# A change to a kernel

A Trainium2 kernel in raw Bass. Each change is traced through the code before it is run; then its result is given, and at the end why.

## The inputs

From the reference program:

~~~python
kernel_name = 'mk_gps_d1_gnn_r8_4f17bc'
~~~

The reference program's inputs, by name, type and shape:

~~~text
x: float32 [1250, 1024]
src: int32 [21250]
dst: int32 [21250]
L0_gnn_W: float32 [1024, 1024]
L0_gnn_b: float32 [1024]
L0_mix_Wq: float32 [1024, 1024]
L0_mix_bq: float32 [1024]
L0_mix_Wk: float32 [1024, 1024]
L0_mix_bk: float32 [1024]
L0_mix_Wv: float32 [1024, 1024]
L0_mix_bv: float32 [1024]
L0_mix_Wo: float32 [1024, 1024]
L0_mix_bo: float32 [1024]
L0_ffn_norm1_w: float32 [1024]
L0_ffn_norm2_w: float32 [1024]
L0_ffn_qkv_w: float32 [3072, 1024]
L0_ffn_qkv_b: float32 [3072]
L0_ffn_out_w: float32 [1024, 1024]
L0_ffn_out_b: float32 [1024]
L0_ffn_gate_w: float32 [8, 1024]
L0_ffn_w1: float32 [8, 256, 1024]
L0_ffn_b1: float32 [8, 256]
L0_ffn_w2: float32 [8, 256, 1024]
L0_ffn_b2: float32 [8, 256]
L0_ffn_w3: float32 [8, 1024, 256]
L0_ffn_b3: float32 [8, 1024]
~~~

## The kernel

This version passes the check below. Parts that the changes do not touch are left out, as marked.

~~~python
import numpy as np
import concourse.bass as bass
from concourse import mybir
from contextlib import ExitStack
F32 = mybir.dt.float32
F32R = mybir.dt.float32r
F16 = mybir.dt.float16
I32 = mybir.dt.int32
ALU = mybir.AluOpType
ACT = mybir.ActivationFunctionType
AX = mybir.AxisListType
N = 1250
D = 1024
TT, TP = 10, 125
KT = D // 128
# ... lines 16 to 19 left out
CH_N = [(0, 512), (512, 512), (1024, 226)]
CH_D = [(0, 512), (512, 512)]
# ... lines 22 to 26 left out
def build(nc, io):
    ctx = ExitStack()
    with ctx:
# ... lines 30 to 53 left out
        for signal, like in (("hi", "lo"), ("e", "m"), ("st1", "st0"), ("slab1", "slab0"), ("sh", "split"), ("rr1", "rr0"), ("rr2", "rr0"), ("rr3", "rr0"),
                             ("rh", "res"), ("in1", "in0"), ("tv", "tr"), ("nb", "tr"), ("rt", "tr"), ("nh", "tr"), ("ms", "sq"),
                             ("rsd", "sq"), ("rmsr", "sq"), ("ag", "var"), ("sd", "var"), ("rc", "var")):
            per_phase[signal] = per_phase[like]
        def before(name):
            ph, _, signal = name.partition("_")
# ... lines 60 to 65 left out
        def sem(name):
            name = before(name)[0]
            if name not in sems:
                sems[name] = ctx.enter_context(nc.semaphore(name))
            return sems[name]
        base = nc.sbuf_base + (-nc.sbuf_base) % 32
        A0 = base
# ... lines 73 to 75 left out
        W0 = RAW0 + 8192
        C0 = W0 + 16384
        cpos = [C0]
        def at(name, shape, dt, off):
            return nc.alloc_sbuf_tensor_at(name, shape, dt, offset=off, align_bytes=16)
        def const(name, cols, dt=F32):
# ... lines 82 to 88 left out
        def scratch(name, rows, cols, dt=F32):
# ... lines 90 to 92 left out
        PS = ctx.enter_context(nc.psum_tensor("products", [128, 2, 1536], F32))
        PX = ctx.enter_context(nc.psum_tensor("small_products", [128, 2, 512], F32))
        T1 = at("work1", [128, 1024], F32, W0)
        T2 = at("work2", [128, 1024], F32, W0 + 4096)
        HI = at("stage_hi", [128, 1024], F32R, W0 + 8192)
        LO = at("stage_lo", [128, 1024], F32R, W0 + 12288)
# ... lines 99 to 104 left out
        b1 = const("b1_col", 16)
        b2 = const("b2_col", 16)
        n1w = const("norm1_col", KT)
        n2w = const("norm2_col", KT)
        stat6 = const("stat6", 12)
        mv = const("mean_var", 2)
        rstd = const("rstd", 1)
        mean_all = const("x1_mean", TT)
        rstd_all = const("x1_rstd", TT)
        dis = const("deg_inv_sqrt", TT)
        zr = const("z_recip", 2)
        small = const("small", 8)
# ... lines 117 to 121 left out
        wk = weights("wk", KT * D, B0)
        wg = weights("wg", KT * D, A0)
        kres = pair("k_resident", TT * D, B0)
        m1T = pair("m1T", KT * D, A0)
        wo = weights("wo", KT * D, B0)
        m3 = pair("m3", KT * D, A0 + 0)
# ... lines 128 to 130 left out
        rT = pair("rT", KT * N, A0)
        wv2 = weights("wv2", KT * D, B0)
        wo2 = weights("wo2", KT * D, A0)
        zT = pair("zT", KT * N, B0)
# ... lines 135 to 147 left out
        ACC = scratch("acc_rows", N, D, F32)
        X1 = scratch("x1_rows", N, D, F32)
        RT = scratch_pair("r_cols", D, N)
# ... lines 151 to 153 left out
        XY = scratch("xy_rows", N, D, F32)
# ... lines 155 to 157 left out
        V, S, P, SP, TE = nc.vector, nc.scalar, nc.gpsimd, nc.sync, nc.tensor
        def wait(eng, name, value):
            if isinstance(value, int) and value <= 0:
                return
            eng.wait_ge(sem(name), before(name)[1] + value)
        def apart(eng):
            eng.sem_inc(sem("apart"), 1)
# ... lines 165 to 173 left out
        def product(out, lhs, rhs, kts, kp, m, chunks, rw, lw=None, last=True, come=None):
            lw = lw or m
# ... lines 176 to 182 stand in the diff
                            end = kt == kts - 1 and l is lhs[1] and last
                            ins = TE.matmul(out[0:m, off:off + n], l[0:kp, kt * lw:kt * lw + m],
                                            r[0:kp, kt * rw + off:kt * rw + off + n], start=first, stop=end)
                        first = False
            return ins
        ends = {}
# ... lines 189 to 195 left out
        ends["q"] = stage_ends("q", 8, 3)
        ends["k"] = stage_ends("k", 10, 2)
        ends["h"] = stage_ends("h", 10, 2)
        ends["m1"] = [("m1_mm", 8), ("m1_lo", 16)]
        ends["m2"] = stage_ends("m2", 8, 2)
        ends["m3"] = [("m3_mm", 8), ("m3_lo", 16), ("ks_col", 1)]
# ... lines 202 to 208 stand in the diff
        ends["op"] = [("op_mm", 10), ("op_rt", 10), ("op_st", 160)]
        ends["gate"] = [("gate_ct", TT), ("gate_st", 16)]
        ends["ex"] = [("ex_mm", 32), ("ex_lo", 48), ("ex_st0", 32 * 24), ("ex_st1", 32 * 24)]
        def copy_words(eng, out, in_):
            ap = [v.bitcast(F32) if v.dtype == F32R else v for v in (out, in_)]
            return eng.dma_start(ap[0], ap[1])
        def ln_store(sp, t):
            wait(sp, "ln_lo", t + 1)
            for part, buf in ((0, HI), (1, LO)):
                copy_words(sp, XN[part][t * TP:(t + 1) * TP, :], buf[0:TP, :]).then_inc(sem("ln_st"), 16)
# ... lines 219 to 223 left out
        def fetch_raw(eng, ph, src, dst, pieces):
            per = pieces // 4
# ... lines 226 to 229 left out
        def store_tile_pair(sp, dst, t, name):
            for part, buf in ((0, HI), (1, LO)):
                copy_words(sp, dst[part].rearrange("(k p) c -> p k c", p=128)[:, :, t * TP:(t + 1) * TP],
                             buf[:, 0:KT * TP].rearrange("p (k c) -> p k c", k=KT)).then_inc(sem(name), 16)
        def row_stream(sp, ph, load, rows_in, rows_out, first=None):
# ... lines 235 to 257 left out
                wait(sp, ph + "_v", 2 * (TT - 1) + (c + 1))
                sums(TT - 1, c)
# ... lines 260 to 271 stand in the diff
        edge_row = at("edge_row", [128, EC], I32, SA)
        edge_pair = at("edge_pair", [128, EC, 2], F32, SA + 704)
# ... lines 274 to 317 left out
        lg = at("logits", [128, 8], F32, A0 + 50112)
        m8 = at("top8", [128, 8], F32, A0 + 50144)
        top_i = at("top_index", [128, 8], mybir.dt.uint32, A0 + 50176)
        top_f = at("top_index_f", [128, 8], F32, A0 + 50208)
        eight = at("expert_number", [128, 8], F32, A0 + 54608)
        mask = at("mask", [128, 8], F32, A0 + 50240)
# ... lines 324 to 329 stand in the diff
        assert A0 + 131072 + 33024 + 4096 <= RAW0
        NT = 2 * TT
        GROUPS = {"c": (8, 10), "b": (4, 8), "a": (0, 4)}
# ... lines 333 to 336 left out
        def group_read(g, b):
            k0, k1 = GROUPS[g]
            v = PS[0:TP, b, 1250:1500] if g == "c" else PX[0:TP, "ab".index(g), 0:4 * TP]
            return v.rearrange("p (k c) -> p k c", k=k1 - k0)
        def pT_part(pb, part, g, j):
            k0, k1 = GROUPS[g]
# ... lines 343 to 345 left out
        def _(sp):
            def load_slab_raw(ph, src, s, b):
                copy_words(sp, RAW[:, b, :], src[s].rearrange("p k m -> p (k m)")).then_inc(sem(f"{ph}_raw{b}"), 16)
# ... lines 349 to 353 left out
            def stream(ph, n, load, store, chunks, used="_mm", ahead=None, late=None):
                per = len(chunks)
                def store_slab(s, b):
                    for c in range(per):
                        q = per * b + c
                        wait(sp, ph + "_lo", s * per + c + 1)
# ... lines 360 to 447 left out
            def mix_first():
                copy_words(sp, bias_a[0:TP, :], io["bo"].partition_broadcast(TP)).then_inc(sem("o_bias"), 16)
                wait(sp, "scattered", 16 * EC)
                copy_words(sp, sorted_e[:, :, :].rearrange("p c e -> p (c e)"),
                           SORTED.rearrange("(p c) e -> p (c e)", p=128)).then_inc(sem("sorted_in"), 16)
                for t in (0, 1):
# ... lines 454 to 478 stand in the diff
                   lambda: fetch_raw(sp, "v", io["Wv2"], wv2, 8))
            copy_words(sp, bias_a[0:TP, :], io["bv2"].partition_broadcast(TP)).then_inc(sem("v2_bias"), 16)
            def store_v(s, c, h):
                for part, buf in ((0, HI), (1, LO)):
                    dst = VR.rearrange("t (h e d) -> t h e d", h=HEADS, e=2)[bass.ds(s * TP, TP), 8 * c:8 * c + 8, part, :]
# ... lines 484 to 487 left out
            def load_head(h, b):
                for part in (0, 1):
                    half = slice(64 * part, 64 * part + 64)
                    copy_words(sp, q_st[b][half, :], QK[part][bass.ds(h * HD, HD), :]).then_inc(sem(f"head{b}"), 16)
                    for dup in (0, 1):
                        copy_words(sp, k_st[b][part][64 * dup:64 * dup + 64, :],
                                     QK[part][bass.ds(h * HD + D, HD), :]).then_inc(sem(f"head{b}"), 16)
# ... lines 495 to 513 left out
                    store_out(HEADS - 2 + b, b, g)
            enter(sp, "att")
# ... lines 516 to 532 stand in the diff
            load_slab_raw("ex", io["W12"], 0, 0)
            wait(sp, "gate_ct", TT)
            copy_words(sp, CTS, combT[0:EXPERTS, :]).then_inc(sem("gate_st"), 16)
# ... lines 536 to 575 left out
        def _(pool):
# ... lines 577 to 592 left out
                                ALU.subtract).then_inc(sem("k_res"), 1)
# ... lines 594 to 626 left out
            P.tensor_tensor(L[0][1][:, 0:1024], RAW[:, 0, :], L[0][0][:, 0:1024].bitcast(F32),
                            ALU.subtract).then_inc(sem("gate_split"), 1)
            enter(pool, "gate")
            for r in rounds(pool, EXPERTS):
                for j in range(2):
                    for b in (0, 1):
                        wait(pool, f"ex_raw{b}", 32 * r + 16 * j + 16)
                        wait(pool, "ex_mm", 4 * r + 2 * j + b - 1)
# ... lines 635 to 637 left out
                        P.tensor_tensor(L[b][1][:, 0:1024], RAW[:, b, :], L[b][0][:, 0:1024].bitcast(F32),
                                        ALU.subtract).then_inc(sem("ex_split"), 1)
# ... lines 640 to 642 left out
        def _(pe):
            def slabs(ph, n, slab_unit, kts, kp, m, rhs, rw, chunks, per_ev, ev, split, prev=None, come=None):
                for r in rounds(pe, n // 2):
                    for b in (0, 1):
                        if split:
                            wait(pe, ph + "_split", 2 * r + b + 1)
                        else:
                            wait(pe, f"{ph}_slab{b}", slab_unit * r + slab_unit)
                        wait(pe, ph + ev, per_ev * (2 * r + b - 1))
                        start = isinstance(r, int)
                        if prev and start:
                            wait(pe, prev[0], prev[1] - (1 - b) * prev[2])
# ... lines 655 to 660 stand in the diff
                wait(pe, ph + "_tv", t)
                for f in range(KT):
                    ins = TE.transpose(PX[:, f // 4, (f % 4) * TP:(f % 4) * TP + TP],
                                       src[0:TP, f * 128:f * 128 + 128], ident[0:TP, 0:TP])
                ins.then_inc(sem(ph + "_tr"), 1)
# ... lines 666 to 668 left out
            slabs("q", 8, 0, KT, 128, 128, xnT, N, CH_N, 3, "_psf", True)
            wait(pe, "edges", 48)
            wait(pe, "sort_tile_n", 1)
# ... lines 672 to 679 stand in the diff
            for off, n in CH_D:
                for kt in range(TT):
                    for part in (0, 1):
                        ins = TE.matmul(PS[:, 0, off:off + n], ones_r[0:TP, :], kres[part][0:TP, kt * D + off:kt * D + off + n],
                                        start=kt == 0 and part == 0, stop=kt == TT - 1 and part == 1)
# ... lines 685 to 696 stand in the diff
                for b in (0, 1):
                    wait(pe, f"mix_slab{b}", 32 * r + 32)
                    wait(pe, "mix_v", 2 * (2 * r + b - 1))
                    for kt in range(KT):
# ... lines 701 to 703 left out
                    product(PS[:, b, :], L[b], m3, KT, 128, TP, CH_D, D).then_inc(sem("mix_mm"), 1)
# ... lines 705 to 716 left out
            for i in range(TT):
                for j in range(TT):
                    ins = TE.matmul(PX[0:TP, 0, 2 * i:2 * i + 2], counts[0:TP, j, i * TP:i * TP + TP],
                                    ones2[0:TP, :], start=j == 0, stop=j == TT - 1)
# ... lines 721 to 738 stand in the diff
                if j % TT == 0:
                    wait(pe, f"head{hb}", 112 * r + 112 * (j // NT + 1))
# ... lines 741 to 747 left out
            def transpose_probs(r, j, g):
                n, b = r * NT + j, j % 2
                k0, k1 = GROUPS[g]
# ... lines 751 to 784 left out
            transpose_probs(end, NT - 1, "b")
            transpose_probs(end, NT - 2, "a")
# ... lines 787 to 801 stand in the diff
            for t in range(TT):
                wait(pe, "gate_log", 1)
                wait(pe, "gate_lg", t)
                TE.transpose(PX[0:TP, 0, 0:8], logT[0:8, t * TP:t * TP + TP], ident[0:8, 0:8]).then_inc(sem("gate_tr"), 1)
                wait(pe, "gate_comb", t + 1)
                wait(pe, "gate_ct", t)
                TE.transpose(PX[0:8, 1, 0:TP], comb[0:TP, :], ident[0:TP, 0:TP]).then_inc(sem("gate_tc"), 1)
            wait(pe, "gate_ct", TT)
            for r in rounds(pe, EXPERTS):
                for j in range(2):
                    for b in (0, 1):
                        wait(pe, "ex_split", 4 * r + 2 * j + b + 1)
                        wait(pe, ("ex_a", "ex_b")[b], 3 * (2 * r + j))
                        product(PS[:, b, :], L[b], zT, KT, 128, 128, CH_N, N).then_inc(sem("ex_mm"), 1)
            enter(pe, "ex")
            wait(pe, "b3_in", 16)
            for r in rounds(pe, TT // 2):
                for b in (0, 1):
# ... lines 820 to 826 stand in the diff
                    ins.then_inc(sem("w3_mm"), 1)
        @block.scalar
        def _(act):
            def stage_hi(ph, n, chunks, src):
                per = len(chunks)
                for r in rounds(act, n // 2):
                    for b in (0, 1):
                        for c in range(per):
# ... lines 835 to 838 left out
                            wait(act, ph + "_val", g + 1)
                            wait(act, f"{ph}_st{h}", 32 * (r * per + q // 2))
                            S.copy(HI[0:rows, 512 * h:512 * h + w], src[0:rows, 512 * h:512 * h + w])\
                                .then_inc(sem(ph + "_hi"), 1)
            def resident_raw_hi(ph, dst, pieces):
                for j in range(pieces):
                    wait(act, f"{ph}_rr{4 * j // pieces}", 16)
                    cols = slice(j * D, (j + 1) * D)
                    S.copy(dst[0][:, cols], dst[2][:, cols]).then_inc(sem(ph + "_rh"), 1)
            for t in range(TT):
                wait(act, "ln_var", t + 1)
                S.activation(rstd[0:TP, :], small[0:TP, 0:1], ACT.Sqrt).then_inc(sem("ln_sd"), 1)
                wait(act, "ln_nb", t + 1)
                wait(act, "ln_st", 64 * t)
                S.copy(HI[0:TP, :], nb[t % 2][0:TP, :]).then_inc(sem("ln_hi"), 1)
# ... lines 854 to 857 left out
            def stage_elu(ph, n, chunks, rows):
                per = len(chunks)
# ... lines 860 to 893 left out
            S.activation(dis[0:TP, :], PX[0:TP, 0, 0:2 * TT].rearrange("p (t e) -> p t e", e=2)[:, :, 0],
                         ACT.Sqrt).then_inc(sem("deg_sd"), 1)
            enter(act, "deg")
            cv = counts[:, :, :]
            def gnn_slab(t):
                b = t % 2
                wait(act, "gnn_mm", t - 1)
# ... lines 901 to 920 stand in the diff
                for b in (0, 1):
                    for c, (off, w) in enumerate(CH_N):
                        q, h = 3 * b + c, (3 * b + c) % 2
                        g = r * 6 + q
                        cols = slice(512 * h, 512 * h + w)
# ... lines 926 to 929 left out
                        S.activation(T1[:, cols], PS[:, b, off:off + w], ACT.Identity,
                                     bias=bqk[:, bass.ds(2 * r + b, 1)]).then_inc(sem("qk_psf"), 1)
                        wait(act, "qk_psf", g + 1)
# ... lines 933 to 938 left out
                        S.copy(HI[:, cols], T2[:, cols]).then_inc(sem("qk_hi"), 1)
# ... lines 940 to 956 left out
            def output_copy(r, j):
# ... lines 958 to 960 left out
                S.copy(o_tmp[0:64, 250 * pb:250 * pb + 250], PX[64:128, 0, 0:250]).then_inc(sem("att_oc"), 1)
            def output_hi(r, j):
# ... lines 963 to 966 left out
                S.copy(o_hi[0:64, oc], o_sum[0:64, oc]).then_inc(sem("att_ohi"), 1)
# ... lines 968 to 988 left out
            output_copy(end, NT - 1)
# ... lines 990 to 1005 stand in the diff
            for t in range(TT):
                wait(act, "gate_top", t + 1)
                S.activation(ex8[0:TP, :], lg[0:TP, :], ACT.Exp, bias=nm1[0:TP, 0:1]).then_inc(sem("gate_e8"), 1)
                wait(act, "gate_tc", t + 1)
                S.copy(combT[0:8, t * TP:t * TP + TP], PX[0:8, 1, 0:TP]).then_inc(sem("gate_ct"), 1)
# ... lines 1011 to 1026 stand in the diff
            enter(act, "ex")
            resident_raw_hi("w3", w3, 16)
        @block.vector
        def _(dve):
            P_SUB = ALU.subtract
            V.memset(ones2[:, :], 1.0).then_inc(sem("ones2_ready"), 1)
            def stage_lo(ph, r, per, q, g, src, cols, rows):
                wait(dve, ph + "_hi", g + 1)
                wait(dve, f"{ph}_st{q % 2}", 32 * (r * per + q // 2))
                V.tensor_tensor(LO[0:rows, cols], src[0:rows, cols], HI[0:rows, cols].bitcast(F32), P_SUB)\
                    .then_inc(sem(ph + "_lo"), 1)
# ... lines 1038 to 1043 left out
            def stats(ph, t, src):
                for k in range(2):
                    V.bn_stats(stat6[0:TP, 6 * k:6 * k + 6], src[0:TP, 512 * k:512 * k + 512]).then_inc(sem(ph + "_bn"), 1)
                wait(dve, ph + "_bn", 2 * t + 2)
                V.bn_aggr(mv[0:TP, :], stat6[0:TP, :]).then_inc(sem(ph + "_ag"), 1)
                wait(dve, ph + "_ag", t + 1)
                V.tensor_scalar(small[0:TP, 0:1], mv[0:TP, 1:2], LN_EPS, None, ALU.add).then_inc(sem(ph + "_var"), 1)
                wait(dve, ph + "_sd", t + 1)
                V.reciprocal(small[0:TP, 1:2], rstd[0:TP, :]).then_inc(sem(ph + "_rc"), 1)
                wait(dve, ph + "_rc", t + 1)
# ... lines 1054 to 1076 left out
            def elu(ph, n, chunks, rows, first):
                per = len(chunks)
# ... lines 1079 to 1092 left out
                                                   ALU.max, ALU.add).then_inc(sem(ph + "_val"), 1)
# ... lines 1094 to 1098 left out
                    .then_inc(sem("q_psf"), 1)
# ... lines 1100 to 1177 left out
                    .then_inc(sem("k_psf"), 1)
# ... lines 1179 to 1181 left out
            def plain(ph, n, chunks, rows, first):
                per = len(chunks)
# ... lines 1184 to 1197 left out
                        .then_inc(sem(ph + "_val"), 1)
# ... lines 1199 to 1211 left out
                                .then_inc(sem(ph + "_lo"), 1)
# ... lines 1213 to 1216 left out
                                       PS[:, b, off:off + w], ALU.mult, ALU.add).then_inc(sem("m2_val"), 1)
# ... lines 1218 to 1277 left out
            V.reciprocal(dis[0:TP, :], dis[0:TP, :]).then_inc(sem("deg_r"), 1)
# ... lines 1279 to 1283 left out
            def gnn_slab(t):
                b = t % 2
                wait(dve, "gnn_sh", t + 1)
                V.tensor_tensor(L[b][1][0:TP, 0:TT * TP].rearrange("p (k c) -> p k c", k=TT),
                                counts[0:TP, :, t * TP:t * TP + TP],
                                L[b][0][0:TP, 0:TT * TP].rearrange("p (k c) -> p k c", k=TT).bitcast(F32), P_SUB)\
                    .then_inc(sem("gnn_slab"), 1)
            def rms(ph, t, src, dst):
                wait(dve, ph + "_sq", t + 1)
                V.tensor_scalar(small[0:TP, 3:4], small[0:TP, 2:3], 1.0 / D, RMS_EPS, ALU.mult, ALU.add)\
                    .then_inc(sem(ph + "_ms"), 1)
                wait(dve, ph + "_rsd", t + 1)
                V.reciprocal(small[0:TP, 5:6], small[0:TP, 4:5]).then_inc(sem(ph + "_rmsr"), 1)
                wait(dve, ph + "_rmsr", t + 1)
                V.tensor_scalar(dst[0:TP, :], src[0:TP, :], small[0:TP, 5:6], None, ALU.mult).then_inc(sem(ph + "_nb"), 1)
            def weighted(ph, t, w, dst):
                wait(dve, ph + "_tr", t + 1)
                wait(dve, ph + "_rt", t)
                V.tensor_tensor(dst[:, :].rearrange("p (a k c) -> p a k c", a=2, k=4),
                                PX[:, :, 0:4 * TP].rearrange("p a (k c) -> p a k c", k=4),
# ... lines 1304 to 1328 stand in the diff
                for b in (0, 1):
                    for c, (off, w) in enumerate(CH_N):
                        q = 3 * b + c
                        g = r * 6 + q
                        cols = slice(512 * (q % 2), 512 * (q % 2) + w)
                        wait(dve, "qk_psf", g + 1)
                        V.tensor_tensor(T2[:, cols], T1[:, cols], cosT[:, off:off + w], ALU.mult).then_inc(sem("qk_c"), 1)
                        wait(dve, "qk_rot", g + 1)
                        V.tensor_tensor(T3[:, cols], T3[:, cols], sinT[:, off:off + w], ALU.mult).then_inc(sem("qk_s"), 1)
                        wait(dve, "qk_s", g + 1)
                        V.tensor_tensor(T2[:, cols], T2[:, cols], T3[:, cols], ALU.add).then_inc(sem("qk_val"), 1)
# ... lines 1340 to 1346 left out
            def row_max(r, j):
                n, b = r * NT + j, j % 2
                wait(dve, "att_sc", n + 1)
                V.reduce_max(mx[0:TP, b:b + 1], PS[0:TP, b, 0:N], AX.X).then_inc(sem("att_mx"), 1)
# ... lines 1351 to 1399 left out
            output_sum(end, NT - 1)
            output_lo(end, NT - 1)
# ... lines 1402 to 1427 stand in the diff
                wait(dve, "gate_tr", t + 1)
                wait(dve, "gate_e8", t)
# ... lines 1430 to 1433 left out
                V.tensor_scalar(nm1[0:TP, 0:1], m8[0:TP, 0:1], -1.0, None, ALU.mult).then_inc(sem("gate_top"), 1)
# ... lines 1435 to 1440 left out
                V.scalar_tensor_tensor(mask[0:TP, :], eight[0:TP, :], top_f[0:TP, 1:2], mask[0:TP, :],
                                       ALU.is_equal, ALU.add).then_inc(sem("gate_c"), 1)
                wait(dve, "gate_c", 8 * t + 5)
                wait(dve, "gate_e8", t + 1)
                V.tensor_tensor(comb[0:TP, :], ex8[0:TP, :], mask[0:TP, :], ALU.mult).then_inc(sem("gate_c"), 1)
                wait(dve, "gate_c", 8 * t + 6)
                V.reduce_sum(small[0:TP, 0:1], comb[0:TP, :], AX.X).then_inc(sem("gate_c"), 1)
                wait(dve, "gate_c", 8 * t + 7)
                V.reciprocal(small[0:TP, 1:2], small[0:TP, 0:1]).then_inc(sem("gate_c"), 1)
                wait(dve, "gate_c", 8 * t + 8)
                V.tensor_scalar(comb[0:TP, :], comb[0:TP, :], small[0:TP, 1:2], None, ALU.mult).then_inc(sem("gate_comb"), 1)
# ... lines 1452 to 1454 left out
            for r in rounds(dve, EXPERTS):
                for j in range(2):
                    for c, (off, w) in enumerate(CH_N):
                        q = 3 * j + c
                        g = r * 6 + q
                        cols = slice(512 * (q % 2), 512 * (q % 2) + w)
# ... lines 1461 to 1467 stand in the diff
                            .then_inc(sem("ex_val"), 1)
                        wait(dve, "ex_val", g + 1)
                        stage_lo("ex", r, 3, q, g, T2, cols, 128)
            enter(dve, "ex")
            resident_raw_lo("w3", w3, 16)
            for r in rounds(dve, TT // 2):
                for b in (0, 1):
                    wait(dve, "w3_mm", 2 * r + b + 1)
                    for c in (0, 1):
# ... lines 1477 to 1479 left out
                        V.tensor_tensor(T1[0:TP, cols], T2[0:TP, cols], PS[0:TP, b, cols], ALU.add).then_inc(sem("w3_v"), 1)
# ... lines 1481 to 1487 left out
def kernel(x, src, dst, L0_gnn_W, L0_gnn_b, L0_mix_Wq, L0_mix_bq, L0_mix_Wk, L0_mix_bk, L0_mix_Wv, L0_mix_bv,
# ... lines 1489 to 1492 left out
    def slabs(w):
        w = np.asarray(w)
        return w.reshape(-1, 128, KT, 128).transpose(0, 3, 2, 1)
# ... lines 1496 to 1521 left out
~~~

## The check

Each version is built for the chip and then run in the instruction-level simulator with its race detector on. The run must end, and the outputs must be finite and agree with the reference within bounds. A version can fail by a data race, a semaphore race, a deadlock, NaN or inf, wrong values, a read of memory that it has not written, or a refusal by the build. The simulator fills memory that was never written with NaN and refuses most reads of bytes that still belong to an earlier tile. The race detector takes semaphore waits and drains, with what follows from them, as order. Queue order serves between TensorE's matmuls and transposes, except in the row-tile case below; on another engine it does not order a compute instruction's write after an earlier compute instruction's read, whatever the distance. It also counts as data races, when nothing orders them, two engines on one PSUM bank and 32-partition quadrant, reads included; two matmuls from different row tiles of one tiling mode into one bank and quadrant; and two Pool instructions in which different Q7 cores both read or both write the same 16 partitions, the cores being counted from each operand's start partition. A wait on an engine's compute instruction covers its earlier compute instructions. Most reads of SBUF or PSUM bytes last written under another tensor's name are refused, padding included.

## Change 1, to the kernel above

~~~diff
--- before.py
+++ after.py
@@ -176,7 +176,7 @@
             first, ins = True, None
             for kt in range(kts):
                 if come:
-                    wait(TE, come[0], come[1] * (kt + 1))
+                    come(kt)
                 for l, rs in ((lhs[0], (rhs[0], rhs[1])), (lhs[1], (rhs[0],))):
                     for r in rs:
                         for off, n in chunks:
@@ -202,7 +202,7 @@
         ends["mix"] = [("mix_mm", 10), ("mix_v", 20), ("mix_st0", 160), ("mix_st1", 160)]
         ends["adj"] = [("adj_ev", GRANULES)]
         ends["deg"] = [("deg_scaled", 1)]
-        ends["gnn"] = [("gnn_mm", 10), ("gnn_rt", 10), ("gnn_st", 16 * 30)]
+        ends["gnn"] = [("gnn_mm", 10), ("gnn_rt", 10), ("gnn_st", 320), ("gnn_sx", 160)]
         ends["qk"] = stage_ends("qk", 16, 3)
         ends["v"] = stage_ends("v", 10, 2)
         ends["att"] = [("att_pv", 80), ("att_olo", 80), ("att_st0", 32 * 40), ("att_st1", 32 * 40)]
@@ -260,12 +260,13 @@
         EX1 = B0 + 65536
         nb = [at(f"norm{b}", [128, D], F32, EX1 + 4096 * b) for b in range(2)]
         tv = at("transposed", [128, KT * TP], F32, EX1 + 8192)
-        EX2 = A0 + 50016 + (-(A0 + 50016)) % 32
+        EX2 = A0 + 80000 - 16384
         nb9 = [at(f"rnorm{b}", [128, D], F32, EX2 + 4096 * b) for b in range(2)]
         tv9 = at("rtransposed", [128, KT * TP], F32, EX2 + 8192)
         u9 = at("u_rows", [128, D], F32, EX2 + 12288)
         EX3 = A0 + 65536
-        nb13 = [at("znorm", [128, D], F32, EX3)] * 2
+        nb13 = [at("znorm0", [128, D], F32, EX3), at("znorm1", [128, D], F32, W0 + 8192)]
+        x_op = [T2, at("work2_other", [128, 1024], F32, W0 + 12288)]
         tv13 = at("ztransposed", [128, KT * TP], F32, EX3 + 4096)
         bias_a2 = at("bias_rows_a2", [128, D], F32, EX3 + 8192)
         SA = A0 + 65536 + 8192 + 512
@@ -324,6 +325,7 @@
         ex8 = at("exp8", [128, 8], F32, A0 + 50272)
         nm1 = at("neg_top", [128, 8], F32, A0 + 50304)
         comb = at("comb", [128, 8], F32, A0 + 50336 + 4096)
+        silu = [at(f"silu{j}", [128, N], F32, A0 + 54656 + 5024 * j) for j in range(2)]
         LG = [pair(f"gslab{b}", 16 * TP, A0 + 131072 + 16000 * b) for b in range(2)]
         ct_tile = [at(f"ct_tile{b}", [128, 128], F32, A0 + 131072 + 32000 + 512 * b) for b in range(2)]
         b3r = at("b3_rows", [128, D], F32, A0 + 131072 + 33024)
@@ -454,25 +456,36 @@
                     rows_resident(HR, hres, t, "gnn_full")
             row_stream(sp, "mix", slab_mix_and_h, io["x"], ACC, mix_first)
             enter(sp, "deg")
-            for t in range(TT):
-                b = t % 2
-                if t >= 1:
-                    wait(sp, "gnn_x1", t)
-                copy_words(sp, T2[0:TP, :], ACC[t * TP:(t + 1) * TP, :]).then_inc(sem("gnn_acc"), 16)
-                wait(sp, "gnn_x1", t + 1)
-                copy_words(sp, X1[t * TP:(t + 1) * TP, :], T1[0:TP, :]).then_inc(sem("gnn_st"), 16)
-                wait(sp, "gnn_rt", t + 1)
-                store_tile_pair(sp, RT, t, "gnn_st")
+            def rt_part(name, part, k0, k1, c0, c1):
+                copy_words(sp, rT[part][:, :].rearrange("p (k c) -> p k c", k=KT)[:, k0:k1, c0:c1],
+                           RT[part].rearrange("(k p) c -> p k c", p=128)[:, k0:k1, c0:c1]).then_inc(sem(name), 16)
+            early = 7
+            for t in range(TT + 2):
+                if t < TT:
+                    if t >= 1:
+                        wait(sp, "gnn_x1", t)
+                    copy_words(sp, T2[0:TP, :], ACC[t * TP:(t + 1) * TP, :]).then_inc(sem("gnn_acc"), 16)
+                    wait(sp, "gnn_x1", t + 1)
+                    copy_words(sp, X1[t * TP:(t + 1) * TP, :], T1[0:TP, :]).then_inc(sem("gnn_sx"), 16)
+                if t >= 2:
+                    wait(sp, "gnn_rt", t - 1)
+                    store_tile_pair(sp, RT, t - 2, "gnn_st")
+                if t == early + 1:
+                    wait(sp, "gnn_slab", TT)
+                    wait(sp, "gnn_st", 32 * early)
+                    rt_part("qk_early", 0, 0, KT, 0, early * TP)
+                    rt_part("qk_early", 1, 0, KT // 2, 0, early * TP)
             def raw_qk(s, b):
                 load_slab_raw("qk", io["Wqk"], s, b)
             for b in (0, 1):
                 raw_qk(b, b)
             enter(sp, "gnn")
+            for part in (0, 1):
+                rt_part("qk_half", part, 0, KT // 2, early * TP, N)
+            rt_part("qk_full", 0, KT // 2, KT, early * TP, N)
+            rt_part("qk_full", 1, KT // 2, KT, 0, N)
             for t, k in ((cosT, "cos"), (sinT, "sin")):
                 copy_words(sp, t[:, :], io[k]).then_inc(sem("rope_tables"), 16)
-            for part in (0, 1):
-                copy_words(sp, rT[part][:, :].rearrange("p (k c) -> p k c", k=KT),
-                             RT[part].rearrange("(k p) c -> p k c", p=128)).then_inc(sem("qk_full"), 16)
             def slab_v(s, b):
                 load_slab("v", RT, s, b, KT, 128, TP)
             stream("qk", 16, raw_qk, store_pair("qk", QK, 128, CH_N, 128), CH_N, "_split", lambda b: slab_v(b, b),
@@ -516,17 +529,19 @@
             load_slab("op", AT, 0, 0, KT, 128, TP)
             fetch_raw(sp, "op", io["Wo2"], wo2, 8)
             copy_words(sp, bias_a2[0:TP, :], io["ob"].partition_broadcast(TP)).then_inc(sem("ob_bias"), 16)
+            def load_x1(t):
+                copy_words(sp, x_op[t % 2][0:TP, :], X1[t * TP:(t + 1) * TP, :]).then_inc(sem(f"op_x1{t % 2}"), 16)
+            load_x1(0)
             for t in range(TT):
                 if t + 1 < TT:
                     if t >= 1:
                         wait(sp, "op_mm", t)
                     load_slab("op", AT, t + 1, (t + 1) % 2, KT, 128, TP)
-                if t >= 1:
-                    wait(sp, "op_xy", t)
-                copy_words(sp, T2[0:TP, :], X1[t * TP:(t + 1) * TP, :]).then_inc(sem("op_x1"), 16)
+                    if t >= 1:
+                        wait(sp, "op_st", 16 * t)
+                    load_x1(t + 1)
                 wait(sp, "op_xy", t + 1)
-                copy_words(sp, XY[t * TP:(t + 1) * TP, :], T2[0:TP, :]).then_inc(sem("op_st"), 16)
-                wait(sp, "op_st", 16 * (t + 1))
+                copy_words(sp, XY[t * TP:(t + 1) * TP, :], x_op[t % 2][0:TP, :]).then_inc(sem("op_st"), 16)
             copy_words(sp, RAW[:, 0, :], io["gate"].rearrange("p k m -> p (k m)")).then_inc(sem("gate_raw0"), 16)
             load_slab_raw("ex", io["W12"], 1, 1)
             wait(sp, "gate_split", 1)
@@ -655,6 +670,10 @@
                         ins = product(PS[:, b, :], L[b], rhs, kts, kp, m, chunks, rw,
                                       come=come if start and b == 0 else None)
                         ins.then_inc(sem(ph + "_mm"), 1)
+            def made(signal, per):
+                def come(kt):
+                    wait(pe, signal, per * (kt + 1))
+                return come
             wait(pe, "consts", 16 * 8)
             def transposes(ph, src, t):
                 wait(pe, ph + "_nb", t + 1)
@@ -672,8 +691,8 @@
             TE.matmul(PX[0:TP, 0, 0:TT], below[0:TP, 0:TP], tile_n[0:TP, :], start=True, stop=True)
             TE.matmul(PX[0:TP, 1, 0:TT], ones_r[0:TP, 0:TP].bitcast(F32), tile_n[0:TP, :], start=True, stop=True)\
                 .then_inc(sem("sort_sums"), 1)
-            slabs("k", 10, 32, KT, 128, TP, wk, D, CH_D, 2, "_psf", False, ("q_psf", 24, 3), ("k_res", 1))
-            slabs("h", 10, 32, KT, 128, TP, wg, D, CH_D, 2, "_val", False, ("k_psf", 20, 2), ("h_res", 1))
+            slabs("k", 10, 32, KT, 128, TP, wk, D, CH_D, 2, "_psf", False, ("q_psf", 24, 3), made("k_res", 1))
+            slabs("h", 10, 32, KT, 128, TP, wg, D, CH_D, 2, "_val", False, ("k_psf", 20, 2), made("h_res", 1))
             wait(pe, "h_val", 20)
             wait(pe, "m1_full", 32 * TT)
             wait(pe, "ones_ready", 1)
@@ -685,12 +704,12 @@
             ins.then_inc(sem("ks_mm"), 1)
             wait(pe, "ks_v", 1)
             slabs("m1", 8, 32, TT, TP, 128, kres, D, CH_D, 2, "_lo", False)
-            slabs("m2", 8, 0, KT, 128, 128, m1T, D, CH_D, 2, "_val", True, ("m1_lo", 16, 2), ("m1_lo", 2))
+            slabs("m2", 8, 0, KT, 128, 128, m1T, D, CH_D, 2, "_val", True, ("m1_lo", 16, 2), made("m1_lo", 2))
             for f in range(KT):
                 ins = TE.transpose(PX[:, f // 4, (f % 4) * 128:(f % 4) * 128 + 128], ksb[:, f * 128:f * 128 + 128],
                                    ident[:, :])
             ins.then_inc(sem("ks_tr"), 1)
-            slabs("m3", 8, 32, KT, 128, 128, wo, D, CH_D, 2, "_lo", False, ("m2_val", 16, 2), ("m3_res", 1))
+            slabs("m3", 8, 32, KT, 128, 128, wo, D, CH_D, 2, "_lo", False, ("m2_val", 16, 2), made("m3_res", 1))
             wait(pe, "m3_lo", 16)
             wait(pe, "ks_col", 1)
             for r in rounds(pe, TT // 2):
@@ -721,18 +740,22 @@
             ins.then_inc(sem("deg_mm"), 1)
             enter(pe, "deg")
             wait(pe, "gnn_full", 32 * TT)
-            for t in range(TT + 1):
+            for t in range(TT + 2):
                 if t < TT:
                     b = t % 2
                     wait(pe, "gnn_slab", t + 1)
                     wait(pe, "gnn_x1", t - 1)
                     product(PS[:, b, :], L[b], hres, TT, TP, TP, CH_D, D).then_inc(sem("gnn_mm"), 1)
-                if t >= 1:
-                    transposes("gnn", nb9[(t - 1) % 2], t - 1)
+                if t >= 2:
+                    transposes("gnn", nb9[t % 2], t - 2)
             wait(pe, "gnn_x1", 10)
-            wait(pe, "qk_full", 32)
-            slabs("qk", 16, 0, KT, 128, 128, rT, N, CH_N, 3, "_psf", True)
-            slabs("v", 10, 32, KT, 128, TP, wv2, D, CH_D, 2, "_val", False, ("qk_psf", 48, 3), ("v_res", 1))
+            wait(pe, "qk_early", 32)
+            wait(pe, "qk_half", 32)
+            def second_half(kt):
+                if kt == KT // 2:
+                    wait(pe, "qk_full", 32)
+            slabs("qk", 16, 0, KT, 128, 128, rT, N, CH_N, 3, "_psf", True, come=second_half)
+            slabs("v", 10, 32, KT, 128, TP, wv2, D, CH_D, 2, "_val", False, ("qk_psf", 48, 3), made("v_res", 1))
             wait(pe, "v_val", 20)
             def scores(r, j):
                 n, b, hb = r * NT + j, j % 2, j // TT % 2
@@ -787,15 +810,15 @@
             transpose_probs(end, NT - 1, "a")
             values(end, NT - 1)
             enter(pe, "att")
-            for t in range(TT + 1):
+            for t in range(TT + 2):
                 if t < TT:
                     b = t % 2
                     wait(pe, f"op_slab{b}", 32 * (t // 2 + 1))
                     wait(pe, "op_y", t - 1)
                     product(PS[:, b, :], L[b], wo2, KT, 128, TP, CH_D, D,
-                            come=("op_res", 1) if t == 0 else None).then_inc(sem("op_mm"), 1)
-                if t >= 1:
-                    transposes("op", nb13[0], t - 1)
+                            come=made("op_res", 1) if t == 0 else None).then_inc(sem("op_mm"), 1)
+                if t >= 2:
+                    transposes("op", nb13[t % 2], t - 2)
             enter(pe, "op")
             wait(pe, "gate_split", 1)
             product(PS[:, 0, :], L[0], zT, KT, 128, 128, CH_N, N).then_inc(sem("gate_mm"), 1)
@@ -820,7 +843,7 @@
                     wait(pe, f"w3_slab{b}", 48 * r + 48)
                     wait(pe, "w3_v", 2 * (2 * r + b - 1))
                     product(PS[:, b, :], LG[b], w3, 2 * KT, 128, TP, CH_D, D, last=False,
-                            come=("w3_res", 1) if isinstance(r, int) and b == 0 else None)
+                            come=made("w3_res", 1) if isinstance(r, int) and b == 0 else None)
                     for off, n in CH_D:
                         ins = TE.matmul(PS[0:TP, b, off:off + n], ct_tile[b][0:EXPERTS, 0:TP],
                                         b3r[0:EXPERTS, off:off + n], start=False, stop=True)
@@ -901,20 +924,22 @@
                 S.copy(L[b][0][0:TP, 0:TT * TP].rearrange("p (k c) -> p k c", k=TT),
                        cv[0:TP, :, t * TP:t * TP + TP]).then_inc(sem("gnn_sh"), 1)
             gnn_slab(0)
-            for t in range(TT):
+            for t in range(TT + 2):
                 if t + 1 < TT:
                     gnn_slab(t + 1)
-                wait(act, "gnn_var", t + 1)
-                S.activation(rstd[0:TP, :], small[0:TP, 0:1], ACT.Sqrt).then_inc(sem("gnn_sd"), 1)
-                wait(act, "gnn_u", t + 1)
-                wait(act, "gnn_tr", t - 1)
-                S.activation(nb9[t % 2][0:TP, :], u9[0:TP, :], ACT.Square, accum_out=small[0:TP, 2:3])\
-                    .then_inc(sem("gnn_sq"), 1)
-                wait(act, "gnn_ms", t + 1)
-                S.activation(small[0:TP, 4:5], small[0:TP, 3:4], ACT.Sqrt).then_inc(sem("gnn_rsd"), 1)
-                wait(act, "gnn_tv", t + 1)
-                wait(act, "gnn_st", 48 * t)
-                S.copy(HI[:, 0:KT * TP], tv9[:, :]).then_inc(sem("gnn_nh"), 1)
+                if t < TT:
+                    wait(act, "gnn_var", t + 1)
+                    S.activation(rstd[0:TP, :], small[0:TP, 0:1], ACT.Sqrt).then_inc(sem("gnn_sd"), 1)
+                    wait(act, "gnn_u", t + 1)
+                    wait(act, "gnn_tr", t - 1)
+                    S.activation(nb9[t % 2][0:TP, :], u9[0:TP, :], ACT.Square, accum_out=small[0:TP, 2:3])\
+                        .then_inc(sem("gnn_sq"), 1)
+                    wait(act, "gnn_ms", t + 1)
+                    S.activation(small[0:TP, 4:5], small[0:TP, 3:4], ACT.Sqrt).then_inc(sem("gnn_rsd"), 1)
+                if t >= 2:
+                    wait(act, "gnn_tv", t - 1)
+                    wait(act, "gnn_st", 32 * (t - 2))
+                    S.copy(HI[:, 0:KT * TP], tv9[:, :]).then_inc(sem("gnn_nh"), 1)
             enter(act, "gnn")
             wait(act, "consts", 128)
             for r in rounds(act, 8):
@@ -990,16 +1015,18 @@
             output_hi(end, NT - 1)
             enter(act, "att")
             resident_raw_hi("op", wo2, 8)
-            for t in range(TT):
-                wait(act, "op_y", t + 1)
-                wait(act, "op_tr", t)
-                S.activation(nb13[0][0:TP, :], T1[0:TP, :], ACT.Square, accum_out=small[0:TP, 2:3])\
-                    .then_inc(sem("op_sq"), 1)
-                wait(act, "op_ms", t + 1)
-                S.activation(small[0:TP, 4:5], small[0:TP, 3:4], ACT.Sqrt).then_inc(sem("op_rsd"), 1)
-                wait(act, "op_tv", t + 1)
-                S.copy(zT[0][:, :].rearrange("p (k c) -> p k c", k=KT)[:, :, t * TP:(t + 1) * TP],
-                       tv13[:, :].rearrange("p (k c) -> p k c", k=KT)).then_inc(sem("op_nh"), 1)
+            for t in range(TT + 2):
+                if t < TT:
+                    wait(act, "op_y", t + 1)
+                    wait(act, "op_tr", t - 1)
+                    S.activation(nb13[t % 2][0:TP, :], T1[0:TP, :], ACT.Square, accum_out=small[0:TP, 2:3])\
+                        .then_inc(sem("op_sq"), 1)
+                    wait(act, "op_ms", t + 1)
+                    S.activation(small[0:TP, 4:5], small[0:TP, 3:4], ACT.Sqrt).then_inc(sem("op_rsd"), 1)
+                if t >= 2:
+                    wait(act, "op_tv", t - 1)
+                    S.copy(zT[0][:, :].rearrange("p (k c) -> p k c", k=KT)[:, :, (t - 2) * TP:(t - 1) * TP],
+                           tv13[:, :].rearrange("p (k c) -> p k c", k=KT)).then_inc(sem("op_nh"), 1)
             enter(act, "op")
             wait(act, "gate_mm", 1)
             S.copy(logT[0:8, :], PS[0:8, 0, 0:N]).then_inc(sem("gate_log"), 1)
@@ -1011,16 +1038,16 @@
             enter(act, "op")
             for r in rounds(act, EXPERTS):
                 for j in range(2):
+                    wait(act, "ex_mm", 4 * r + 2 * j + 1)
+                    wait(act, "ex_b", 6 * r + 3 * (j - 1))
+                    apart(act)
+                    for off, w in CH_N:
+                        S.activation(silu[j][:, off:off + w], PS[:, 0, off:off + w], ACT.Silu,
+                                     bias=b1[:, bass.ds(2 * r + j, 1)]).then_inc(sem("ex_a"), 1)
                     for c, (off, w) in enumerate(CH_N):
                         q, h = 3 * j + c, (3 * j + c) % 2
                         g = r * 6 + q
                         cols = slice(512 * h, 512 * h + w)
-                        if c == 0:
-                            wait(act, "ex_mm", 4 * r + 2 * j + 1)
-                        wait(act, "ex_b", g - 1)
-                        apart(act)
-                        S.activation(T1[:, cols], PS[:, 0, off:off + w], ACT.Silu,
-                                     bias=b1[:, bass.ds(2 * r + j, 1)]).then_inc(sem("ex_a"), 1)
                         wait(act, "ex_val", g + 1)
                         wait(act, f"ex_st{h}", 32 * (r * 3 + q // 2))
                         S.copy(HI[:, cols], T2[:, cols]).then_inc(sem("ex_hi"), 1)
@@ -1304,25 +1331,28 @@
                                 w[:, :].rearrange("p (a k) -> p a k", a=2).unsqueeze(3).broadcast_to([128, 2, 4, TP]),
                                 ALU.mult).then_inc(sem(ph + "_tv"), 1)
             gnn_slab(0)
-            for t in range(TT):
+            for t in range(TT + 2):
                 if t + 1 < TT:
                     gnn_slab(t + 1)
-                b = t % 2
-                wait(dve, "gnn_acc", 16 * (t + 1))
-                wait(dve, "gnn_mm", t + 1)
-                wait(dve, "gnn_st", 48 * t)
-                V.scalar_tensor_tensor(T1[0:TP, :], PS[0:TP, b, 0:D], dis[0:TP, t:t + 1], T2[0:TP, :],
-                                       ALU.mult, ALU.add).then_inc(sem("gnn_x1"), 1)
-                wait(dve, "gnn_x1", t + 1)
-                stats("gnn", t, T1)
-                V.tensor_copy(mean_all[0:TP, t:t + 1], mv[0:TP, 0:1])
-                V.tensor_copy(rstd_all[0:TP, t:t + 1], small[0:TP, 1:2])
-                V.tensor_scalar(u9[0:TP, :], T1[0:TP, :], mv[0:TP, 0:1], small[0:TP, 1:2], ALU.subtract, ALU.mult)\
-                    .then_inc(sem("gnn_u"), 1)
-                rms("gnn", t, u9, nb9[b])
-                weighted("gnn", t, n1w, tv9)
-                wait(dve, "gnn_nh", t + 1)
-                V.tensor_tensor(LO[:, 0:KT * TP], tv9[:, :], HI[:, 0:KT * TP].bitcast(F32), P_SUB).then_inc(sem("gnn_rt"), 1)
+                if t < TT:
+                    b = t % 2
+                    wait(dve, "gnn_acc", 16 * (t + 1))
+                    wait(dve, "gnn_mm", t + 1)
+                    wait(dve, "gnn_sx", 16 * t)
+                    V.scalar_tensor_tensor(T1[0:TP, :], PS[0:TP, b, 0:D], dis[0:TP, t:t + 1], T2[0:TP, :],
+                                           ALU.mult, ALU.add).then_inc(sem("gnn_x1"), 1)
+                    wait(dve, "gnn_x1", t + 1)
+                    stats("gnn", t, T1)
+                    V.tensor_copy(mean_all[0:TP, t:t + 1], mv[0:TP, 0:1])
+                    V.tensor_copy(rstd_all[0:TP, t:t + 1], small[0:TP, 1:2])
+                    V.tensor_scalar(u9[0:TP, :], T1[0:TP, :], mv[0:TP, 0:1], small[0:TP, 1:2], ALU.subtract, ALU.mult)\
+                        .then_inc(sem("gnn_u"), 1)
+                    rms("gnn", t, u9, nb9[b])
+                if t >= 2:
+                    weighted("gnn", t - 2, n1w, tv9)
+                    wait(dve, "gnn_nh", t - 1)
+                    V.tensor_tensor(LO[:, 0:KT * TP], tv9[:, :], HI[:, 0:KT * TP].bitcast(F32), P_SUB)\
+                        .then_inc(sem("gnn_rt"), 1)
             enter(dve, "gnn")
             wait(dve, "rope_tables", 32)
             for r in rounds(dve, 8):
@@ -1402,26 +1432,29 @@
             enter(dve, "att")
             resident_raw_lo("op", wo2, 8)
             wait(dve, "ob_bias", 16)
-            for t in range(TT):
-                b = t % 2
-                wait(dve, "op_x1", 16 * (t + 1))
-                V.tensor_scalar(T1[0:TP, :], T2[0:TP, :], mean_all[0:TP, t:t + 1], rstd_all[0:TP, t:t + 1],
-                                ALU.subtract, ALU.mult).then_inc(sem("op_u"), 1)
-                wait(dve, "op_u", t + 1)
-                V.tensor_tensor(T1[0:TP, :], T1[0:TP, :], bias_a2[0:TP, :], ALU.add).then_inc(sem("op_ub"), 1)
-                wait(dve, "op_ub", t + 1)
-                wait(dve, "op_mm", t + 1)
-                V.tensor_tensor(T1[0:TP, :], T1[0:TP, :], PS[0:TP, b, 0:D], ALU.add).then_inc(sem("op_y"), 1)
-                wait(dve, "op_y", t + 1)
-                V.tensor_tensor(T2[0:TP, :], T2[0:TP, :], T1[0:TP, :], ALU.add).then_inc(sem("op_xy"), 1)
-                rms("op", t, T1, nb13[0])
-                weighted("op", t, n2w, tv13)
-                wait(dve, "op_nh", t + 1)
-                tile = slice(t * TP, (t + 1) * TP)
-                V.tensor_tensor(zT[1][:, :].rearrange("p (k c) -> p k c", k=KT)[:, :, tile],
-                                tv13[:, :].rearrange("p (k c) -> p k c", k=KT),
-                                zT[0][:, :].rearrange("p (k c) -> p k c", k=KT)[:, :, tile].bitcast(F32), P_SUB)\
-                    .then_inc(sem("op_rt"), 1)
+            for t in range(TT + 2):
+                if t < TT:
+                    b = t % 2
+                    wait(dve, "op_nb", t)
+                    wait(dve, f"op_x1{b}", 16 * (t // 2 + 1))
+                    V.tensor_scalar(T1[0:TP, :], x_op[b][0:TP, :], mean_all[0:TP, t:t + 1], rstd_all[0:TP, t:t + 1],
+                                    ALU.subtract, ALU.mult).then_inc(sem("op_u"), 1)
+                    wait(dve, "op_u", t + 1)
+                    V.tensor_tensor(T1[0:TP, :], T1[0:TP, :], bias_a2[0:TP, :], ALU.add).then_inc(sem("op_ub"), 1)
+                    wait(dve, "op_ub", t + 1)
+                    wait(dve, "op_mm", t + 1)
+                    V.tensor_tensor(T1[0:TP, :], T1[0:TP, :], PS[0:TP, b, 0:D], ALU.add).then_inc(sem("op_y"), 1)
+                    wait(dve, "op_y", t + 1)
+                    V.tensor_tensor(x_op[b][0:TP, :], x_op[b][0:TP, :], T1[0:TP, :], ALU.add).then_inc(sem("op_xy"), 1)
+                    rms("op", t, T1, nb13[b])
+                if t >= 2:
+                    weighted("op", t - 2, n2w, tv13)
+                    wait(dve, "op_nh", t - 1)
+                    tile = slice((t - 2) * TP, (t - 1) * TP)
+                    V.tensor_tensor(zT[1][:, :].rearrange("p (k c) -> p k c", k=KT)[:, :, tile],
+                                    tv13[:, :].rearrange("p (k c) -> p k c", k=KT),
+                                    zT[0][:, :].rearrange("p (k c) -> p k c", k=KT)[:, :, tile].bitcast(F32), P_SUB)\
+                        .then_inc(sem("op_rt"), 1)
             enter(dve, "op")
             wait(dve, "gate_iota", 1)
             for t in range(TT):
@@ -1461,7 +1494,8 @@
                         if c == 0:
                             wait(dve, "ex_mm", 4 * r + 2 * j + 2)
                         wait(dve, "ex_a", g + 1)
-                        V.scalar_tensor_tensor(T2[:, cols], PS[:, 1, off:off + w], b2[:, bass.ds(2 * r + j, 1)], T1[:, cols],
+                        V.scalar_tensor_tensor(T2[:, cols], PS[:, 1, off:off + w], b2[:, bass.ds(2 * r + j, 1)],
+                                               silu[j][:, off:off + w],
                                                ALU.add, ALU.mult).then_inc(sem("ex_b"), 1)
                         wait(dve, "ex_b", g + 1)
                         V.tensor_tensor(T2[:, cols], T2[:, cols], combB[:, r, off:off + w], ALU.mult)\
~~~

### Trace

1. Hunks in diff order.
 - `product`: `come` becomes a callable taking `kt`.
 - `ends["gnn"]`: `gnn_st` 480 becomes 320, and `gnn_sx` 160 is added.
 - Buffers: EX2 moves to A0+63616. `nb13[1]` goes at W0+8192 and `x_op[1]` at W0+12288. Two `silu` rows start at A0+54656.
 - SP gnn: the RT store lags two tiles, and part of `rT` is loaded at t=8. The remainder uses `qk_half` and `qk_full`.
 - SP op: X1 loads are double buffered on `op_x10` and `op_x11`.
 - PE: adds `made`, transposes at lag 2 in gnn and op, and `second_half`.
 - ACT and DVE gnn and op: the tail work lags two tiles.
 - ex: ACT issues three Silu into `silu[j]`, and DVE reads them.

2. `come` callers. k, h, m1/m2, m3, v, op and w3 all pass `made(...)`, which yields the same `per * (kt + 1)`. qk passes `second_half`. `made` is defined before the first `slabs` call. No tuple caller is left in the printed lines. Closed.

3. rT coverage. Columns 0:875 of part 0 (all k) and of part 1 (k 0..3) arrive on `qk_early`, 2×16=32. `qk_half` brings columns 875:1250, k 0..3, both parts, 32. `qk_full` brings part 0 k 4..7 columns 875: and part 1 k 4..7 all columns, 32. The union is everything. The first product waits for early and half, and at kt=4 for full. Only kt≥4 needs the full set. `come` runs for the first slab only, and later slabs follow on the same queue. Closed.

4. Does the early load overwrite live bytes? rT[0] is A0..A0+40000. rT[1] k 0..3 ends at A0+60000. EX2 spans A0+63616..A0+80000: nb9 to 71808, tv9 to 75808, u9 from 75904 to 80000. They are disjoint. `counts` was below the old EX2 at A0+50016, and its last gnn reader is the slab-9 subtraction. SP does `wait(sp, "gnn_slab", TT)`, and DVE waited for `gnn_sh`, so the ACT copy is covered too. Closed.

5. Is RT in DRAM complete for 875 columns? At t=8 SP has issued `store_tile_pair` for tiles 0..6, seven pairs, 224 counts, and waits `32 * early`=224. That is all that was issued, so no later DMA can fill the count. Later stores touch columns from 875. Closed.

6. EX2 now reaches over SA = A0+74240, where edge data sat. DVE, ACT and SP pass `enter(..., "deg")` first, and deg_scaled follows the matmuls over the finished counts. Some users of those edge buffers are in left-out lines. The printed order puts them before deg.

7. gnn progress by hand.
 - t=0: SP loads acc; x1 reaches 1; X1 is stored on sx.
 - t=2: PE product(2) needs gnn_slab 3 (DVE made slab 2 at t=1) and x1 1. It then transposes tile 0 with nb 1. ACT Square(2) needs gnn_tr 1, just produced. DVE weighted(0) needs tr 1 and rt 0. ACT's HI copy needs tv 1 and st 0. DVE makes rt 1, and SP stores tile 0.
 - t=8: SP waits rt 7, st 224 and slab 10. DVE made slab 9 at the head of t=8, after gnn_sh 10, which ACT issued after gnn_mm 8. rt 7 comes from DVE t=8, whose acc 144 SP had already issued. No cycle.
 - t=10, 11: tiles 8 and 9 drain. Totals are rt 10, st 320, sx 160, equal to `ends`.

8. With no weighted call in trips 0 and 1, does `u9` at t=1 overwrite what `rms` of t=0 still reads? DVE queue order gives nothing. `wait(dve, "gnn_x1", t + 1)` waits on a later DVE instruction, and a wait covers earlier ones. It precedes u9's write. The same wait covers small[5:6]. Closed.

9. nb9[t%2] is rewritten by ACT at t after `gnn_tr >= t-1`, that is tile t-2, the same buffer. PE reads nb9[t%2] for tile t-2, so parity agrees. HI for tile t-2 waits `32*(t-2)`, all earlier pairs landed. LO follows via gnn_nh. T1 waits on `gnn_sx` 16t. PX is rewritten only after `gnn_tv`. Closed.

10. PE once waited for `qk_full`, issued after `enter(sp, "gnn")`. `qk_half` is also issued after it, so the order from gnn's end to PE's qk work stands.

11. op loads. SP issues x1(0), x1(1), and then at t=1 waits op_st 16 before x1(2) reuses T2. At t=8 it waits op_st 128, all eight stores so far. Each parity semaphore has one load in flight, and DVE waits `16*(t//2+1)`. Total op_st is 160. Closed.

12. T1 in op: the first instruction of trip t rewrites T1 while rms of t-1 may read it. `wait(dve, "op_nb", t)` orders it, and the ACT Square read is behind op_sq. `x_op[b]` is read, then written after the self-wait `op_y`. `nb13[b]` waits `op_tr` t-1. PS[b] waits op_y t-1. PE t=2 needs slab 2, issued by SP at t=1 after op_mm 1, so there is no cycle.

13. W0+8192 and W0+12288 share bytes with HI and LO. op users start after `enter(..., "att")`, which waits for att stores. ex writes HI and LO after `enter(..., "op")`: rt 10 covers the transposes and st 160 covers the x_op stores. HI and LO are rewritten under their own names before being read. Closed.

14. silu space: A0+54656 to 59656 and A0+59680 to 64680. `eight` ends at 54640. wo2 there is dead after op_mm 10. nb13 starts at 65536. Whether the w3 fetch touches this range before the end of ex is in left-out lines.

15. ex counts. silu[j] at (r,j) was last read at g = 6(r-1)+3j+2, needing ex_b = 6r+3(j-1), exactly the wait. DVE waits ex_a g+1. PE b=0 waits `3*(2r+j)`, all Silu reads of the previous half. PS[:,0] and PS[:,1] are three banks each, so ACT and DVE use separate banks. T2 chunk g-2: its HI read is covered by the ex_hi wait inside stage_lo, its LO read by the ex_b self-wait of g-1. ACT's HI copies need ex_val, which needs ex_a and ex_mm b=1, both available. Closed.

16. The shared-semaphore table is left out. If "st" had a gnn entry of 480, later waits would be off. The printed lines show no such entry, and the new names sx, early, half, x10 and x11 bring no visible conflict.

17. Forecast: no fault follows from the printed lines. The riskiest new access is the early rT write over `counts` at t=8, closed by `wait(sp, "gnn_slab", TT)`. Residual risk lies in the unseen phase table and in unseen buffers. A pass is expected.

Verdict before the run: it passes the check (chance of passing: 80 in 100).

### Result

The version passed the check.

## Why change 1 passed

A near version failed with a data race:

~~~text
RaceCondition: Single-core race (core 0)
WRITE(work1_49) without proper synchronization with prior op READ(work1_49) which is DVE instruction #2504, but this WRITE is only synchronized with DVE instructions through #2503.
Prior Instruction I-15338 : DVE TensorScalarPtr wait:S[rmsr]>=11 out=[dt.float32@znorm0_124_set:[[1024, 125], [1, 1024]]] in=[dt.float32@work1_49_set:[[1024, 125], [1, 1024]], dt.float32@small_73_set+5:[[8, 125], [1, 1]]] op0=AluOpType.mult reverse0=False op1=AluOpType.bypass reverse1=False apply_transpose=False is_tensor_scalar_addr=False is_scalar_tensor_tensor=False is_tensor_tensor_scan=False negate_second_output=False  update:S[nb]++1
[cut]
~~~

From that version to this one:

~~~diff
--- before.py
+++ after.py
@@ -1436,4 +1436,5 @@
                 if t < TT:
                     b = t % 2
+                    wait(dve, "op_nb", t)
                     wait(dve, f"op_x1{b}", 16 * (t // 2 + 1))
                     V.tensor_scalar(T1[0:TP, :], x_op[b][0:TP, :], mean_all[0:TP, t:t + 1], rstd_all[0:TP, t:t + 1],
~~~

The place most easily broken is `T1` in the op loop. Formerly every trip ran `weighted("op", t, ...)`. Its waits on `op_tr` and `op_nh` followed the `op_nb` increment through PE and ACT, so the next trip's write to `T1` was ordered. Now trips 0 and 1 run no `weighted`, and the wait on `op_x1{b}` says nothing about `rms`.

The near version lacks only `wait(dve, "op_nb", t)`. Its message names a read of `work1` that writes `znorm0` and increments `S[nb]`, waiting for `S[rmsr]>=11`. With ten gnn trips counted before it, that is `rms` of op tile 0. The unordered write is then the first `tensor_scalar` of trip 1. The self-wait on `rmsr` ordered DVE's instructions only through the reciprocal, in line with "only synchronized with DVE instructions through #2503". Trip 2 has the same gap (not run). From trip 3 on, `wait(dve, "op_nh", t - 1)` in the trip before covers the read, because ACT's `op_tv` wait follows it.

The deciding rule is the checker's, as stated with the check and shown by the message: queue order on Vector does not order a write after an earlier read. The gnn loop needs no such line. `wait(dve, "gnn_x1", t + 1)` comes before `u9` is rewritten.

On a chip. No chip run of this version is shown, and a pass in the simulator leaves that open.

The trace in hindsight. The forecast was right. Step 12 decided it: it names `wait(dve, "op_nb", t)` as what orders the `T1` rewrite after `rms`. One detail is false: step 2 lists m1 among the callers that pass `made(...)`, while `slabs("m1", ...)` passes no `come` at all, and `made("m1_lo", 2)` belongs to m2. Nothing in the forecast rests on it. Step 17 calls the early `rT` load over `counts` the riskiest access, while the near run shows the `T1` rewrite failing without its wait. Steps 4 and 6 rested on left-out lines for the place of `counts` and the edge buffers, and step 4 did not place `hres`. Step 14 left the w3 fetch open, and step 16 guessed at the phase table. The pass settles these doubts for the checker only.

To carry over. When a loop's tail work is delayed by some trips, check the first trips, where that tail is absent, for every buffer whose rewrite was ordered only by the tail's waits. On Vector, this checker wants a semaphore wait or an explicit drain between an earlier read and the rewrite.
